# A change to a kernel

A Trainium2 kernel in raw Bass. Each change is traced through the code before it is run; then its result is given, and at the end why.

## The inputs

From the reference program:

~~~python
kernel_name = 'mk_flamingo_gated_d1_seqx_r4_e39b7e'
~~~

The reference program's inputs, by name, type and shape:

~~~text
x: float32 [8, 512, 256]
ctx_1024: float32 [8, 1601, 256]
g_xattn: float32 [1]
g_ffn: float32 [1]
L0_xattn_Wq: float32 [256, 256]
L0_xattn_Wk: float32 [256, 256]
L0_xattn_Wv: float32 [256, 256]
L0_xattn_Wo: float32 [256, 256]
L0_ffn_router_w: float32 [8, 256]
L0_ffn_w1: float32 [8, 256, 1024]
L0_ffn_w2: float32 [8, 1024, 256]
~~~

## The kernel

This version passes the check below. Parts that the changes do not touch are left out, as marked.

~~~python
from contextlib import ExitStack
import concourse.bass as bass
from concourse import mybir
ALU = mybir.AluOpType
ACT = mybir.ActivationFunctionType
AX = mybir.AxisListType
F32 = mybir.dt.float32
BF16 = mybir.dt.bfloat16
I32 = mybir.dt.int32
U32 = mybir.dt.uint32
SP_ENGINE = mybir.EngineType.SP
P = 128
B, N, D = 8, 512, 256
L = 1601
H = 16
DH = D // H
E, HID = 8, 1024
EPS = 1e-5
KC = D // P
NT = N // P
LT = (L + P - 1) // P
GH = 4
G = H // GH
STEPS = G * LT
UNITS = 2 * STEPS
RING = 4
# ... lines 27 to 30 left out
KCHUNK = 4
KCOLS = [(L * i) // KCHUNK for i in range(KCHUNK + 1)]
KCMAX = max(KCOLS[i + 1] - KCOLS[i] for i in range(KCHUNK))
CHUNKS = KC + KC * KCHUNK
VF = (LT + 1) // 2
TOKENS = B * N
ROW = D + 2
BLK = 256
REGION = TOKENS + BLK
SPARE = E * REGION
NBLK = (2 * TOKENS) // BLK + E - 1
# ... lines 42 to 57 stand in the diff
        self.b, self.tail, self.cur, self.next = b, tail, cur, nxt
        has = {"tail": tail, "cur": cur, "next": nxt}
        order = [FILL_AT[s] for s in sorted(FILL_AT) if has[FILL_AT[s][0]]]
# ... lines 61 to 63 left out
        before = sum(1 for kind, _, _ in FILL_AT.values() if kind == "next")
        first = before + sum(1 for kind, _, _ in FILL_AT.values() if kind != "tail")
        if isinstance(b, int) and b < 1:
# ... lines 67 to 71 left out
    def fill(self, s):
        if s not in FILL_AT:
            return None
        kind, name, i = FILL_AT[s]
        return (name, i) if {"tail": self.tail, "cur": self.cur, "next": self.next}[kind] else None
    def made(self, name, i):
        return self.base + self.number[(name, i)] + 1
def over_batches(eng, run):
    run(Iteration(-1, tail=False, cur=False))
    run(Iteration(0, tail=False))
    with eng.Fori(1, B - 1) as b:
        run(Iteration(b))
    run(Iteration(B - 1, nxt=False))
    run(Iteration(B, cur=False, nxt=False))
def wait(eng, sem, value):
    if not (isinstance(value, int) and value <= 0):
        eng.wait_ge(sem, value)
def wait_apart(eng, sem, value, passed):
    eng.wait_ge(sem, value)
# ... lines 91 to 101 stand in the diff
                          out, routed, q_parts_dram, k_parts_dram):
    ident, tri, ones, seen, pad_row = keep["ident"], keep["tri"], keep["ones"], keep["seen"], keep["pad_row"]
    x_rows = x.rearrange("b (t p) c -> b p t c", p=P)
    out_rows = out[0:TOKENS, :].rearrange("(b t p) c -> b p t c", p=P, t=NT)
    ctx_rows = ctx_t.rearrange("b (k p) l -> b p k l", p=P)
    with ExitStack() as ctx:
        def sb(name, shape, dt=F32):
            return ctx.enter_context(nc.sbuf_tensor(name, shape, dt))
        def sem(name):
            return ctx.enter_context(nc.semaphore(name))
# ... lines 112 to 114 left out
        vz = sb("vz", [P, RING, GH, 32])
        v_ones = sb("v_ones", [P, 2, LT, H, DH + 1])
        ctx_sb = sb("ctx_sb", [P, KC, L])
        x_in = sb("x_in", [P, NT, D])
        x_t = sb("x_t", [P, KC, N])
        x2 = sb("x2", [P, NT, D])
        routed_rows = sb("routed_rows", [P, 2, NT, ROW])
        parts = sb("parts", [P, 2, 3, N], BF16)
        resid = sb("resid", [P, 2, N])
# ... lines 124 to 141 left out
        mv1 = sb("mv1", [P, NT, 2])
        rstd1 = sb("rstd1", [P, 2, NT])
        stats2 = sb("stats2", [P, NT, 6])
        mv2 = sb("mv2", [P, NT, 2])
        rstd2 = sb("rstd2", [P, 2, NT])
# ... lines 147 to 153 stand in the diff
        slot = sb("slot", [P, NT, E])
        region_at = sb("region_at", [P, E])
        first_of = sb("first_of", [P, E])
        token = sb("token", [P, NT])
        place = sb("place", [P, 2, NT], U32)
        scores = ctx.enter_context(nc.psum_tensor("scores", [P, 2 * SLOTS, N], F32))
        acc = ctx.enter_context(nc.psum_tensor("acc", [P, N], F32))
        spare = ctx.enter_context(nc.psum_tensor("spare", [P, N], F32))
        weights_in = sem("weights_in")
# ... lines 163 to 165 left out
        dve_setup = sem("dve_setup")
        stack_in = [sem(f"stack_in_{g}") for g in range(G)]
        x_loaded = sem("x_loaded")
        ctx_loaded = sem("ctx_loaded")
# ... lines 170 to 178 left out
        fill_taken = sem("fill_taken")
        high_ready = sem("high_ready")
        middle_ready = sem("middle_ready")
        parts_ready = sem("parts_ready")
# ... lines 183 to 185 left out
        rstd_step = sem("rstd_step")
        xn_ready = sem("xn_ready")
        rden_ready = sem("rden_ready")
        stats2_done = sem("stats2_done")
# ... lines 190 to 204 stand in the diff
        def _(sp):
            for g_sb, g_in in ((gx, g_xattn), (gf, g_ffn)):
                sp.dma_start(g_sb[:, :], g_in.partition_broadcast(P)).then_inc(gates_in, 16)
            def run(it):
                b = it.b
                if it.next:
                    if it.cur:
                        wait_apart(sp, fill_taken, it.base, passed_sp)
                    sp.dma_start(x_in[:, :, :], x_rows[b + 1]).then_inc(x_loaded, 16)
                    sp.dma_start(ctx_sb[:, :, :], ctx_rows[b + 1]).then_inc(ctx_loaded, 16)
                    if isinstance(b, int) and b < 0:
                        for w_sb, w in ((wq_sb, wq_t), (wk_sb, wk_t), (wv_sb, wv_t), (wo_sb, wo_t), (router_sb, router_t)):
                            sp.dma_start(w_sb[:, :, :], w.rearrange("(k p) n -> p k n", p=P)).then_inc(weights_in, 16)
                if it.cur:
                    wait(sp, scores_ready, b * UNITS)
                    load_stacks(3)
                if it.tail:
                    sp.dma_start(x2[:, :, :], x_rows[b - 1]).then_inc(x2_loaded, 16)
                    sp.wait_ge(fill_taken, it.made("out_proj", 1))
                    sp.dma_start(out_rows[b - 1], x2[:, :, :]).then_inc(x2_stored, 16)
                if it.next:
                    if it.cur:
                        for g in range(G):
                            sp.wait_ge(stack_in[g], (b + 1) * LOADS)
                    for c in range(CHUNKS):
                        sp.wait_ge(parts_ready, (b + 1) * CHUNKS + c + 1)
                        if c < KC:
                            sp.dma_start(q_parts_dram[:, c * P:(c + 1) * P, :].rearrange("s p n -> p s n"),
                                         parts[:, c % 2, :, :]).then_inc(parts_stored[c % 2], 16)
                        else:
                            m, i = (c - KC) // KCHUNK, (c - KC) % KCHUNK
                            n = KCOLS[i + 1] - KCOLS[i]
                            sp.dma_start(k_parts_dram[:, m * P:(m + 1) * P, KCOLS[i]:KCOLS[i + 1]].rearrange("s p n -> p s n"),
                                         parts[:, c % 2, :, 0:n]).then_inc(parts_stored[c % 2], 16)
                    for half in range(2):
                        wait_apart(sp, parts_stored[half], (b + 2) * (CHUNKS // 2) * 16, passed_sp)
                    for g in range(G - 1):
                        if it.cur:
                            sp.wait_ge(scores_ready, b * UNITS + (g + 1) * 2 * LT)
# ... lines 244 to 250 stand in the diff
                    heads = slice(g * GH * DH, (g + 1) * GH * DH)
                    sp.dma_start(q_stack[rows, g, :, :], q_parts_dram[Q_PART[blk], heads, :].rearrange(
                        "(h c) n -> c h n", c=DH)).then_inc(stack_in[g], 16)
                    sp.dma_start(k_stack[rows, g, :, :], k_parts_dram[K_PART[blk], heads, :].rearrange(
                        "(h c) n -> c h n", c=DH)).then_inc(stack_in[g], 16)
            over_batches(sp, run)
        @block.tensor
        def _(pe):
            pe.wait_ge(constants, 1)
            def fill(it, name, i):
# ... lines 261 to 267 stand in the diff
                    if i == 0 and isinstance(b, int) and b < 0:
                        pe.wait_ge(weights_in, N_WEIGHTS * 16)
                    for k in range(KC):
                        mm = pe.matmul(spare[:, :], wq_sb[:, k, i * P:(i + 1) * P], x_t[:, k, :],
                                       start=(k == 0), stop=(k == KC - 1))
                elif name == "k":
                    if i == 0:
                        pe.wait_ge(ctx_loaded, (b + 2) * 16)
                    m, c = i // KCHUNK, i % KCHUNK
                    for k in range(KC):
                        mm = pe.matmul(spare[:, 0:KCOLS[c + 1] - KCOLS[c]], wk_sb[:, k, m * P:(m + 1) * P],
                                       ctx_sb[:, k, KCOLS[c]:KCOLS[c + 1]], start=(k == 0), stop=(k == KC - 1))
                elif name == "v":
                    for lt in range(2 * i, min(2 * i + 2, LT)):
                        r = rows_of(lt)
                        for k in range(KC):
                            mm = pe.matmul(spare[0:r, (lt % 2) * D:(lt % 2 + 1) * D], ctx_sb[:, k, lt * P:lt * P + r],
                                           wv_sb[:, k, :], start=(k == 0), stop=(k == KC - 1))
                elif name == "o_turn":
# ... lines 287 to 292 left out
                elif name == "out_proj":
                    for t in (2 * i, 2 * i + 1):
                        for k in range(KC):
# ... lines 296 to 302 stand in the diff
                    for t in range(NT):
                        for k in range(KC):
# ... lines 305 to 311 stand in the diff
            def unit_scores(b, s, p):
                u = 2 * s + p
                g, lt = s // LT, s % LT
                if lt == 0 and p == 0:
                    pe.wait_ge(stack_in[g], (b + 1) * LOADS)
                wait(pe, exp_done, b * UNITS + (u - SLOTS + 1 if u >= SLOTS else (-1, 0, -2)[u]))
# ... lines 318 to 322 left out
            def weigh(b, s):
                lt = s % LT
                r = rows_of(lt)
                pe.wait_ge(vz_ready, b * STEPS + s + 1)
                if lt == 0:
                    wait(pe, acc_taken, b * G + s // LT)
# ... lines 329 to 332 left out
            def run(it):
                for s in range(STEPS):
                    if it.cur:
                        unit_scores(it.b, s, 0)
                    if it.fill(s):
                        fill(it, *it.fill(s))
                    if it.cur:
                        unit_scores(it.b, s, 1)
                    if s >= 2 and it.cur:
                        weigh(it.b, s - 2)
                    if s < 2 and it.tail:
                        weigh(it.b - 1, STEPS + s - 2)
            over_batches(pe, run)
        @block.scalar
        def _(act):
            act.wait_ge(gates_in, 32)
            act.activation(tgx[:, :], gx[:, :], ACT.Tanh).then_inc(tanh_ready, 1)
            act.activation(tgf[:, :], gf[:, :], ACT.Tanh).then_inc(tanh_ready, 1)
            def take(it, name, i):
                b = it.b
                if name in ("q", "k"):
                    c = i if name == "q" else KC + i
                    n = N if name == "q" else KCOLS[i % KCHUNK + 1] - KCOLS[i % KCHUNK]
                    act.wait_ge(fill_ready, it.made(name, i))
                    wait(act, parts_stored[c % 2], ((b + 1) * (CHUNKS // 2) + c // 2) * 16)
                    act.activation(parts[:, c % 2, 0, 0:n], spare[:, 0:n], ACT.Copy,
                                   scale=D ** -0.5 if name == "q" else 1.0).then_inc(high_ready, 1)
                elif name == "v":
                    act.wait_ge(fill_ready, it.made(name, i))
                    if i == 0 and (not isinstance(b, int) or b > 0):
                        act.wait_ge(vz_ready, b * STEPS)
                    m = min(2, LT - 2 * i)
                    r = rows_of(2 * i) if m == 1 else P
                    act.copy(v_ones[0:r, (b + 1) % 2, 2 * i:2 * i + m, :, 0:DH],
                             spare[0:r, 0:m * D].rearrange("p (t h c) -> p t h c", t=m, h=H)).then_inc(fill_taken, 1)
                elif name == "logits":
                    act.wait_ge(fill_taken, it.made("logits", 0))
                    act.activation(prob[:, 1, :, :], prob[:, 0, :, :], ACT.Exp).then_inc(route_exp, 1)
            def run(it):
                b = it.b
                for s in range(STEPS):
# ... lines 374 to 379 left out
                    for p in range(2):
# ... lines 381 to 384 left out
                        if p == 0:
                            wait(act, pv_done, b * STEPS + s - RING + 1)
                        for j in (2 * p, 2 * p + 1):
                            e = act.activation(probs[0:r, s % RING, j, :], scores[0:r, 2 * (u % SLOTS) + j % 2, :],
                                               ACT.Exp, bias=negmax[0:r, u % 4, j % 2:j % 2 + 1],
                                               accum_out=z[0:r, s % RING, j:j + 1])
                        e.then_inc(exp_done, 1)
            over_batches(act, run)
        @block.vector
        def _(dve):
# ... lines 395 to 400 stand in the diff
                dve.memset(first_of[:, e:e + 1], float(E - e))
            dve.wait_ge(tanh_ready, 2)
            dve.wait_ge(constants, 1)
            def bc(ap):
# ... lines 405 to 415 stand in the diff
                if name in ("x_turn", "attn_turn", "row_turn"):
                    to = {"x_turn": x_t, "attn_turn": attn_t, "row_turn": row_t}[name]
                    dve.tensor_copy(to[:, i, :], spare[:, :]).then_inc(fill_taken, 1)
                elif name in ("q", "k"):
                    c = i if name == "q" else KC + i
                    n = N if name == "q" else KCOLS[i % KCHUNK + 1] - KCOLS[i % KCHUNK]
                    dve.wait_ge(high_ready, (b + 1) * CHUNKS + c + 1)
                    dve.scalar_tensor_tensor(out=resid[:, c % 2, 0:n], in0=spare[:, 0:n],
                                             scalar=D ** -0.5 if name == "q" else 1.0, in1=parts[:, c % 2, 0, 0:n],
                                             op0=ALU.mult, op1=ALU.subtract).then_inc(fill_taken, 1)
                elif name == "o_turn":
                    of = spare[:, :].rearrange("p (t j c) -> p t j c", t=NT, j=GH)
                    dve.reciprocal(rden[:, :, :], of[:, :, :, DH]).then_inc(rden_ready, 1)
                    dve.wait_ge(rden_ready, b * G + i + 1 if i < G - 1 else b * G)
                    dve.tensor_tensor(attn[:, :, i * GH * DH:(i + 1) * GH * DH].rearrange("p t (j c) -> p t j c", j=GH),
                                      of[:, :, :, 0:DH], rden[:, :, :].unsqueeze(3).to_broadcast([P, NT, GH, DH]),
                                      ALU.mult).then_inc(fill_taken, 1)
                elif name == "out_proj":
                    if i == 0:
                        dve.wait_ge(x2_loaded, b * 16)
                    view = x2[:, 2 * i:2 * i + 2, :].rearrange("p t c -> p (t c)")
                    dve.scalar_tensor_tensor(out=view, in0=spare[:, :], scalar=tgx[:, 0:1], in1=view,
# ... lines 438 to 480 stand in the diff
                dve.reciprocal(rz[0:r, s % RING, :], z[0:r, s % RING, :]).then_inc(rz_ready, 1)
            def take_acc(b, g):
                dve.wait_ge(pv_done, b * STEPS + (g + 1) * LT)
                dve.tensor_copy(o_acc[:, :], acc[:, :]).then_inc(acc_taken, 1)
            def run(it):
                b = it.b
                for s in range(STEPS):
                    for p in range(2):
                        if it.cur:
# ... lines 490 to 492 left out
                            dve.tensor_reduce(negmax[0:r, u % 4, :], scores[0:r, 2 * (u % SLOTS):2 * (u % SLOTS) + 2, :],
                                              AX.X, ALU.max, negate=True).then_inc(negmax_ready, 1)
                        if p == 0 and s == 2 and it.tail:
                            take_acc(b - 1, G - 1)
                        if p == 0 and it.cur and s in (LT + 2, 2 * LT + 2, 3 * LT + 2):
                            take_acc(b, s // LT - 1)
                        if p == 1 and s == 0 and it.tail:
                            reciprocals(b - 1, STEPS - 1)
                        if p == 1 and s > 0 and it.cur:
                            reciprocals(b, s - 1)
# ... lines 503 to 528 stand in the diff
            dve.wait_ge(dve_setup, 2)
            over_batches(dve, run)
        @block.gpsimd
        def _(pool):
            pool.memset(ident[:, :], 0.0).then_inc(keep["built"], 1)
            pool.memset(tri[:, :], 1.0).then_inc(keep["built"], 1)
            pool.memset(ones[:, :], 1.0).then_inc(keep["built"], 1)
            pool.memset(pad_row[:, 0:D + 1], 0.0).then_inc(keep["built"], 1)
            pool.iota(token[:, :], pattern=[[P, NT]], base=0, channel_multiplier=1,
                      allow_small_or_imprecise_dtypes=True).then_inc(keep["built"], 1)
            pool.iota(pad_row[:, D + 1:D + 2].bitcast(U32), pattern=[[0, 1]], base=TOKENS,
                      channel_multiplier=1).then_inc(keep["built"], 1)
            pool.wait_ge(keep["built"], 6)
            pool.affine_select(out=ident[:, :], in_=ident[:, :], compare_op=ALU.not_equal, fill=1.0, base=0,
                               pattern=[[-1, P]], channel_multiplier=1).then_inc(keep["built"], 1)
            pool.affine_select(out=tri[:, :], in_=tri[:, :], compare_op=ALU.is_gt, fill=0.0, base=0,
# ... lines 545 to 562 stand in the diff
                pool.wait_ge(rz_ready, b * STEPS + s + 1)
                wait(pool, pv_done, b * STEPS + s - RING + 1)
                pool.tensor_tensor(vz[0:r, s % RING, :, 0:DH + 1], v_ones[0:r, b % 2, lt, g * GH:(g + 1) * GH, :],
                                   rz[0:r, s % RING, :].unsqueeze(2).to_broadcast([r, GH, DH + 1]),
                                   ALU.mult).then_inc(vz_ready, 1)
            def run(it):
                b = it.b
                for s in range(STEPS):
                    if s == 0 and it.cur:
                        pool.wait_ge(fill_taken, it.base)
                    if it.cur and s >= 1:
# ... lines 574 to 607 stand in the diff
    HB = BLK // P
    w1_rows = w1.rearrange("e (k p) h -> e p k h", p=P)
    w2_rows = w2.rearrange("e (k p) c -> e p k c", p=P)
    MIDDLE = NBLK - 5
    assert MIDDLE % 2 == 0
    with ExitStack() as ctx:
        def sb(name, shape, dt=F32):
            return ctx.enter_context(nc.sbuf_tensor(name, shape, dt))
        def psum(name, shape):
            return ctx.enter_context(nc.psum_tensor(name, shape, F32))
        def sem(name):
            return ctx.enter_context(nc.semaphore(name))
# ... lines 620 to 646 left out
        plan_step = sem("plan_step")
# ... lines 648 to 654 left out
        gates_taken = sem("gates_taken")
        hidden_ready = sem("hidden_ready")
        gelu_done = sem("gelu_done")
# ... lines 658 to 664 stand in the diff
            run(2, 0, False)
            with eng.Fori(0, MIDDLE // 2) as i:
                run(i * 2 + 3, 1, False)
# ... lines 668 to 671 left out
        def _(sp):
            sp.wait_ge(plan_ready, 1)
            with sp.Fori(0, E) as e:
                at = nc.values_load(plan[0:1, 2, bass.ds(e, 1)], engines=[SP_ENGINE], min_val=0, max_val=SPARE)
                for half in range(HB):
                    sp.dma_start(routed[bass.ds(at + half * P, P), :], pad_row[:, :]).then_inc(pads_in, 16)
            for half in range(HB):
                sp.dma_start(routed[SPARE + half * P:SPARE + (half + 1) * P, :], pad_row[:, :]).then_inc(pads_in, 16)
            sp.wait_ge(pads_in, (E + 1) * HB * 16)
            def load(j, slot):
                e = nc.values_load(plan[0:1, 0, bass.ds(j, 1)], engines=[SP_ENGINE], min_val=0, max_val=E - 1)
                at = nc.values_load(plan[0:1, 1, bass.ds(j, 1)], engines=[SP_ENGINE], min_val=0, max_val=SPARE)
# ... lines 684 to 691 stand in the diff
            with sp.Fori(0, (NBLK - 3) // 2) as i:
                load(i * 2 + 2, 0)
                load(i * 2 + 3, 1)
            load(NBLK - 1, (NBLK - 1) % 2)
        @block.tensor
        def _(pe):
            pe.wait_ge(numbers, 1)
            pe.matmul(ps_count[:, 0:E], ones[:, :], seen[:, :], start=True, stop=True).then_inc(counted, 1)
            def turn(j, slot):
                pe.wait_ge(rows_in[slot], (j // 2 + 1) * 16)
                wait(pe, rows_taken, j)
# ... lines 703 to 707 left out
            def first(j, slot):
                pe.wait_ge(rows_taken, j + 1)
                pe.wait_ge(w1_in[slot], (j // 2 + 1) * 16)
                for h in range(HC):
                    if h % 2 == 0:
                        wait(pe, gelu_done, (j - 1) * (HC // 2) + h // 2 + 1)
# ... lines 714 to 717 left out
                    if h % 2:
                        mm.then_inc(hidden_ready, 1)
            def second(j, slot, half):
                if half == 0:
                    pe.wait_ge(w2_in[slot], (j // 2 + 1) * 16)
                    pe.wait_ge(gelu_done, (j + 1) * (HC // 2))
                    wait(pe, scaled, (j - 1) * HB)
# ... lines 725 to 727 left out
                mm.then_inc(y_ready, 1)
# ... lines 729 to 741 left out
        def _(act):
            def run(j, slot, last):
                for q in range(HC // 2):
                    act.wait_ge(hidden_ready, j * (HC // 2) + q + 1)
                    if q == 0:
                        wait(act, y_ready, (j - 1) * HB)
                    act.activation(hidden[:, slot, 2 * q:2 * q + 2, :].rearrange("p h n -> p (h n)"), ps_hidden[:, q, :],
                                   ACT.Gelu).then_inc(gelu_done, 1)
            run(0, 0, False)
# ... lines 751 to 757 stand in the diff
            dve.wait_ge(numbers, 1)
            dve.wait_ge(counted, 1)
            chain(dve.tensor_copy(count[:, :], ps_count[:, 0:E]))
            chain(dve.tensor_scalar(count_up[:, :], count[:, :], float(BLK - 1), None, ALU.add))
            chain(dve.tensor_scalar(blocks_i[:, :], count_up[:, :], BLK.bit_length() - 1, None, ALU.logical_shift_right))
            chain(dve.tensor_copy(blocks_of[:, :], blocks_i[:, :]))
            chain(dve.tensor_tensor_scan(last_of[:, :], ones_e[:, :], blocks_of[:, :], 0.0, ALU.mult, ALU.add))
            chain(dve.tensor_tensor(past[:, :, :], number[:, :].unsqueeze(2).to_broadcast([P, NBLK, E]),
# ... lines 766 to 783 left out
            def take_gates(j, slot):
                wait(dve, added, (j - 1) * HB * 16)
                dve.wait_ge(rows_in[slot], (j // 2 + 1) * 16)
                dve.tensor_copy(gate_token[:, slot, :, :], rows[:, slot, :, D:ROW]).then_inc(gates_taken, 1)
            def scale(j, slot, half):
                dve.wait_ge(y_ready, (j + 1) * HB)
                dve.tensor_scalar(result[:, slot, half, :], ps_y[:, slot, half * D:(half + 1) * D],
                                  gate_token[:, slot, half, 0:1], None, ALU.mult).then_inc(scaled, 1)
            def run(j, slot, last):
                if not last:
                    take_rows(j + 1, 1 - slot)
                for half in range(HB):
                    if half == 0:
                        dve.wait_ge(gates_taken, j)
                        wait(dve, added, (j - 2) * HB * 16)
# ... lines 799 to 806 left out
            for half in range(HB):
                if half == 0:
                    dve.wait_ge(gates_taken, NBLK)
                    wait(dve, added, (NBLK - 2) * HB * 16)
                scale(NBLK - 1, (NBLK - 1) % 2, half)
        @block.gpsimd
        def _(pool):
            pool.iota(number[:, :], pattern=[[1, NBLK]], base=0, channel_multiplier=0,
                      allow_small_or_imprecise_dtypes=True).then_inc(numbers, 1)
            def add(j, slot):
                for half in range(HB):
                    pool.wait_ge(scaled, j * HB + half + 1)
                    if not (isinstance(j, int) and j == 0 and half == 0):
                        wait_apart(pool, added, (j * HB + half) * 16, passed_pool)
                    pool.indirect_dma_start(
                        out=out, out_offset=bass.IndirectOffsetOnAxis(gate_token[:, slot, half, 1:2].bitcast(U32), 0),
                        in_=result[:, slot, half, :], in_offset=None, compute_op=ALU.add).then_inc(added, 16)
            add(0, 0)
            over_blocks(pool, lambda j, slot, last: add(j, slot))
            pool.wait_ge(added, NBLK * HB * 16)
def flamingo_block(nc, x, ctx_t, g_xattn, g_ffn, wq_t, wk_t, wv_t, wo_t, router_t, w1, w2, out):
# ... lines 828 to 830 left out
    with ExitStack() as ctx:
        keep = {name: ctx.enter_context(nc.sbuf_tensor(name, [P, n], F32))
                for name, n in (("ident", P), ("tri", P), ("ones", P), ("seen", E), ("pad_row", ROW))}
        keep["built"] = ctx.enter_context(nc.semaphore("built"))
# ... lines 835 to 864 left out
~~~

## The check

Each version is built for the chip and then run in the instruction-level simulator with its race detector on. The run must end, and the outputs must be finite and agree with the reference within bounds. A version can fail by a data race, a semaphore race, a deadlock, NaN or inf, wrong values, a read of memory that it has not written, or a refusal by the build. The simulator fills memory that was never written with NaN and refuses most reads of bytes that still belong to an earlier tile.

## Change 1, to the kernel above

~~~diff
--- before.py
+++ after.py
@@ -42,16 +42,14 @@
 LOADS = 16 * 2 * BLOCKS
 FILL_AT = {
     3: ("tail", "o_turn", 3), 4: ("tail", "attn_turn", 0), 5: ("tail", "attn_turn", 1),
-    6: ("tail", "out_proj", 0), 7: ("tail", "out_proj", 1),
-    9: ("next", "x_turn", 0), 10: ("next", "x_turn", 1),
-    11: ("tail", "row_turn", 0), 12: ("tail", "row_turn", 1), 13: ("tail", "logits", 0),
-    14: ("next", "q", 0), 15: ("next", "q", 1),
-    16: ("cur", "o_turn", 0),
-    17: ("next", "k", 0), 18: ("next", "k", 1), 19: ("tail", "prefix", 0),
-    20: ("next", "k", 2), 22: ("next", "k", 3), 24: ("next", "k", 4), 26: ("next", "k", 5),
-    28: ("next", "k", 6), 29: ("cur", "o_turn", 1), 31: ("next", "k", 7),
-    33: ("next", "v", 0), 35: ("next", "v", 1), 37: ("next", "v", 2), 39: ("next", "v", 3),
-    41: ("next", "v", 4), 42: ("cur", "o_turn", 2), 44: ("next", "v", 5), 46: ("next", "v", 6),
+    6: ("tail", "out_proj", 0), 7: ("tail", "out_proj", 1), 9: ("next", "v", 0), 11: ("next", "v", 1),
+    13: ("next", "v", 2), 14: ("tail", "row_turn", 0), 15: ("next", "v", 3), 16: ("cur", "o_turn", 0),
+    17: ("tail", "row_turn", 1), 19: ("tail", "logits", 0),
+    20: ("next", "x_turn", 0), 21: ("next", "x_turn", 1), 22: ("next", "q", 0), 24: ("next", "q", 1),
+    25: ("next", "k", 0), 27: ("next", "k", 1), 28: ("next", "k", 2), 29: ("cur", "o_turn", 1),
+    30: ("next", "k", 3), 32: ("next", "k", 4), 34: ("next", "k", 5), 36: ("next", "k", 6),
+    37: ("tail", "prefix", 0), 38: ("next", "k", 7), 40: ("next", "v", 4), 42: ("cur", "o_turn", 2),
+    44: ("next", "v", 5), 47: ("next", "v", 6),
 }
 class Iteration:
     def __init__(self, b, tail=True, cur=True, nxt=True):
@@ -91,11 +89,16 @@
     eng.sem_inc(passed, 1)
 class Chain:
     def __init__(self, eng, sem, before):
-        self.eng, self.sem, self.n = eng, sem, before
+        self.eng, self.sem, self.n, self.any = eng, sem, before, False
     def __call__(self, ins):
-        self.n = self.n + 1
+        self.n, self.any = self.n + 1, True
         ins.then_inc(self.sem, 1)
-        self.eng.wait_ge(self.sem, self.n)
+    def settle(self):
+        if self.any:
+            self.eng.wait_ge(self.sem, self.n)
+def in_turn(chain, steps):
+    chain.settle()
+    next(steps, None)
 def rows_of(lt):
     return min(P, L - lt * P)
 def attention_and_routing(nc, keep, x, ctx_t, g_xattn, g_ffn, wq_t, wk_t, wv_t, wo_t, router_t,
@@ -147,7 +150,8 @@
         minus_half = sb("minus_half", [P, NT])
         prob = sb("prob", [P, 3, NT, E])
         one_hot = sb("one_hot", [P, 2, NT, E])
-        tmp = sb("tmp", [P, NT, E])
+        tmp = sb("tmp", [P, 2, NT, E])
+        zero = sb("zero", [P, 1])
         top = sb("top", [P, 8, NT])
         chosen = sb("chosen", [P, NT, E])
         seen_at = sb("seen_at", [P, NT, E])
@@ -190,15 +194,17 @@
         mv2_ready = sem("mv2_ready")
         rstd2_step = sem("rstd2_step")
         rows_ready = sem("rows_ready")
+        logits_max = sem("logits_max")
         route_exp = sem("route_exp")
         route_step = sem("route_step")
-        chosen_ready = sem("chosen_ready")
         place_step = sem("place_step")
-        routed_out = sem("routed_out")
+        rows_out = sem("rows_out")
         x2_stored = sem("x2_stored")
-        pads_stored = sem("pads_stored")
+        centred1 = sem("centred1")
+        centred2 = sem("centred2")
+        rows1_ready = sem("rows1_ready")
         passed_sp, passed_dve, passed_pool = (sem(f"passed_{e}") for e in ("sp", "dve", "pool"))
-        PLACE_STEPS = 2 * 5 + 1
+        ROUTE_STEPS, PLACE_STEPS = 26, 6
         block = ctx.enter_context(nc.Block())
         N_WEIGHTS = 5
         @block.sync
@@ -244,7 +250,7 @@
                         load_stacks(g)
                 if it.tail:
                     sp.wait_ge(x2_stored, b * 16)
-                    wait_apart(sp, rows_ready, b, passed_sp)
+                    wait_apart(sp, rows_ready, 2 * b, passed_sp)
             def load_stacks(g):
                 for blk in range(BLOCKS):
                     rows = slice(blk * DH, (blk + 1) * DH)
@@ -261,7 +267,7 @@
                 b = it.b
                 wait(pe, fill_taken, it.made(name, i) - 1)
                 if name == "x_turn":
-                    pe.wait_ge(xn_ready, b + 2)
+                    pe.wait_ge(xn_ready, 2 * (b + 2))
                     for t in range(NT):
                         mm = pe.transpose(spare[:, t * P:(t + 1) * P], x_in[:, t, i * P:(i + 1) * P], ident[:, :])
                 elif name == "q":
@@ -296,7 +302,7 @@
                             mm = pe.matmul(spare[:, (t % 2) * D:(t % 2 + 1) * D], attn_t[:, k, t * P:(t + 1) * P],
                                            wo_sb[:, k, :], start=(k == 0), stop=(k == KC - 1))
                 elif name == "row_turn":
-                    pe.wait_ge(rows_ready, b)
+                    pe.wait_ge(rows_ready, 2 * b)
                     for t in range(NT):
                         mm = pe.transpose(spare[:, t * P:(t + 1) * P], routed_rows[:, 0, t, i * P:(i + 1) * P], ident[:, :])
                 elif name == "logits":
@@ -305,7 +311,7 @@
                             mm = pe.matmul(spare[:, t * E:(t + 1) * E], row_t[:, k, t * P:(t + 1) * P],
                                            router_sb[:, k, :], start=(k == 0), stop=(k == KC - 1))
                 else:
-                    pe.wait_ge(chosen_ready, b)
+                    pe.wait_ge(route_step, b * ROUTE_STEPS)
                     pe.matmul(spare[:, 0:NT * E], tri[:, :], chosen[:, :, :], start=True, stop=False)
                     mm = pe.matmul(spare[:, 0:NT * E], ones[:, :], seen_at[:, :, :], start=False, stop=True)
                 mm.then_inc(fill_ready, 1)
@@ -395,6 +401,7 @@
             dve.memset(vz[:, :, :, :], 0.0)
             dve.memset(v_ones[:, :, :, :, :], 1.0)
             dve.memset(minus_half[:, :], -0.5)
+            dve.memset(zero[:, :], 0.0)
             dve.memset(seen[:, :], 0.0).then_inc(dve_setup, 1)
             for e in range(E):
                 dve.memset(region_at[:, e:e + 1], float(e * REGION))
@@ -405,11 +412,16 @@
                 return ap.unsqueeze(2).to_broadcast([P, NT, E])
             def pick(chain, k, values, free):
                 chain(dve.tensor_reduce(top[:, k, :], values, AX.X, ALU.max))
-                chain(dve.tensor_tensor(tmp[:, :, :], values, bc(top[:, k, :]), ALU.is_equal))
-                chain(dve.tensor_tensor(tmp[:, :, :], tmp[:, :, :],
+                yield
+                chain(dve.tensor_tensor(tmp[:, 0, :, :], values, bc(top[:, k, :]), ALU.is_equal))
+                yield
+                chain(dve.tensor_tensor(tmp[:, 0, :, :], tmp[:, 0, :, :],
                                         first_of[:, :].unsqueeze(1).to_broadcast([P, NT, E]), ALU.mult))
-                chain(dve.tensor_reduce(top[:, free, :], tmp[:, :, :], AX.X, ALU.max))
-                chain(dve.tensor_tensor(one_hot[:, k, :, :], tmp[:, :, :], bc(top[:, free, :]), ALU.is_equal))
+                yield
+                chain(dve.tensor_reduce(top[:, free, :], tmp[:, 0, :, :], AX.X, ALU.max))
+                yield
+                chain(dve.tensor_tensor(one_hot[:, k, :, :], tmp[:, 0, :, :], bc(top[:, free, :]), ALU.is_equal))
+                yield
             def take(it, name, i):
                 b = it.b
                 dve.wait_ge(fill_ready, it.made(name, i))
@@ -438,43 +450,60 @@
                                              op0=ALU.mult, op1=ALU.add).then_inc(fill_taken, 1)
                 elif name == "logits":
                     lg = spare[:, 0:NT * E].rearrange("p (t e) -> p t e", t=NT)
-                    chain = Chain(dve, route_step, (b - 1) * ROUTE_STEPS)
-                    chain(dve.tensor_reduce(top[:, 7, :], lg, AX.X, ALU.max))
+                    dve.tensor_reduce(top[:, 7, :], lg, AX.X, ALU.max).then_inc(logits_max, 1)
+                    dve.wait_ge(logits_max, b)
                     dve.tensor_tensor(prob[:, 0, :, :], lg, bc(top[:, 7, :]), ALU.subtract).then_inc(fill_taken, 1)
                 elif name == "prefix":
-                    chain = Chain(dve, place_step, (b - 1) * PLACE_STEPS)
                     dve.tensor_tensor(slot[:, :, :], spare[:, 0:NT * E].rearrange("p (t e) -> p t e", t=NT),
                                       region_at[:, :].unsqueeze(1).to_broadcast([P, NT, E]), ALU.add).then_inc(fill_taken, 1)
-                    dve.wait_ge(fill_taken, it.made("prefix", 0))
-                    for k in range(2):
-                        chain(dve.tensor_tensor(tmp[:, :, :], slot[:, :, :], one_hot[:, k, :, :], ALU.mult))
-                        chain(dve.tensor_reduce(top[:, 6, :], tmp[:, :, :], AX.X, ALU.add))
-                        chain(dve.tensor_copy(place[:, k, :], top[:, 6, :]))
-                        chain(dve.tensor_copy(routed_rows[:, k, :, D].unsqueeze(2), top[:, 4 + k, :].unsqueeze(2)))
-                        chain(dve.tensor_copy(routed_rows[:, k, :, D + 1].bitcast(U32).unsqueeze(2), token[:, :].unsqueeze(2)))
-                    chain(dve.tensor_scalar(token[:, :], token[:, :], float(N), None, ALU.add))
-            def route(b):
+            def route(b, chain):
                 dve.wait_ge(route_exp, b)
-                chain = Chain(dve, route_step, (b - 1) * ROUTE_STEPS + 1)
                 chain(dve.tensor_reduce(top[:, 6, :], prob[:, 1, :, :], AX.X, ALU.add))
+                yield
                 chain(dve.reciprocal(top[:, 7, :], top[:, 6, :]))
+                yield
                 chain(dve.tensor_tensor(prob[:, 0, :, :], prob[:, 1, :, :], bc(top[:, 7, :]), ALU.mult))
-                pick(chain, 0, prob[:, 0, :, :], 2)
-                chain(dve.tensor_scalar(tmp[:, :, :], one_hot[:, 0, :, :], -2.0, None, ALU.mult))
-                chain(dve.tensor_tensor(prob[:, 2, :, :], prob[:, 0, :, :], tmp[:, :, :], ALU.add))
-                pick(chain, 1, prob[:, 2, :, :], 3)
+                yield
+                yield from pick(chain, 0, prob[:, 0, :, :], 2)
+                chain(dve.tensor_scalar(tmp[:, 0, :, :], one_hot[:, 0, :, :], -2.0, None, ALU.mult))
+                yield
+                chain(dve.tensor_tensor(prob[:, 2, :, :], prob[:, 0, :, :], tmp[:, 0, :, :], ALU.add))
+                yield
+                yield from pick(chain, 1, prob[:, 2, :, :], 3)
                 chain(dve.tensor_tensor(top[:, 6, :], top[:, 0, :], top[:, 1, :], ALU.add))
+                yield
                 chain(dve.reciprocal(top[:, 7, :], top[:, 6, :]))
+                yield
                 chain(dve.tensor_scalar(top[:, 7, :], top[:, 7, :], tgf[:, 0:1], None, ALU.mult))
-                for k in range(2):
-                    chain(dve.tensor_tensor(top[:, 4 + k, :], top[:, k, :], top[:, 7, :], ALU.mult))
+                yield
+                chain(dve.tensor_tensor(top[:, 4:6, :], top[:, 0:2, :],
+                                        top[:, 7, :].unsqueeze(1).to_broadcast([P, 2, NT]), ALU.mult))
+                yield
                 chain(dve.tensor_tensor(chosen[:, :, :], one_hot[:, 0, :, :], one_hot[:, 1, :, :], ALU.add))
+                yield
                 chain(dve.tensor_copy(seen_at[:, 0, :], seen[:, :]))
+                yield
                 for t in range(1, NT):
                     chain(dve.tensor_tensor(seen_at[:, t, :], seen_at[:, t - 1, :], chosen[:, t - 1, :], ALU.add))
-                dve.tensor_tensor(seen[:, :], seen_at[:, NT - 1, :], chosen[:, NT - 1, :], ALU.add).then_inc(chosen_ready, 1)
-                dve.wait_ge(chosen_ready, b)
-            ROUTE_STEPS = 1 + 3 + 5 + 2 + 5 + 3 + 2 + 1 + 1 + (NT - 1)
+                    yield
+                chain(dve.tensor_tensor(seen[:, :], seen_at[:, NT - 1, :], chosen[:, NT - 1, :], ALU.add))
+                yield
+            def place_rows(it, chain):
+                dve.wait_ge(fill_taken, it.made("prefix", 0))
+                chain(dve.tensor_tensor(tmp[:, :, :, :], slot[:, :, :].unsqueeze(1).to_broadcast([P, 2, NT, E]),
+                                        one_hot[:, :, :, :], ALU.mult))
+                yield
+                chain(dve.tensor_reduce(top[:, 6:8, :], tmp[:, :, :, :], AX.X, ALU.add))
+                yield
+                chain(dve.tensor_copy(place[:, :, :], top[:, 6:8, :]))
+                yield
+                chain(dve.tensor_copy(routed_rows[:, :, :, D], top[:, 4:6, :]))
+                yield
+                chain(dve.tensor_copy(routed_rows[:, :, :, D + 1].bitcast(U32),
+                                      token[:, :].unsqueeze(1).to_broadcast([P, 2, NT])))
+                yield
+                chain(dve.tensor_scalar(token[:, :], token[:, :], float(N), None, ALU.add))
+                yield
             def reciprocals(b, s):
                 r = rows_of(s % LT)
                 dve.wait_ge(exp_done, b * UNITS + 2 * s + 2)
@@ -503,26 +532,35 @@
                         f = it.fill(s)
                         if f and f[0] != "v" and p == (f[0] in ("q", "k")):
                             take(it, *f)
-                        if p == 1 and it.next and 2 <= s < 2 + NT:
-                            t = s - 2
+                        if p == 1 and it.tail and s == 7:
+                            dve.wait_ge(fill_taken, it.made("out_proj", 1))
+                        if p == 1 and it.tail and s in (8, 9):
+                            for t in range(2 * (s - 8), 2 * (s - 8) + 2):
+                                dve.bn_stats(stats2[:, t, :], x2[:, t, :]).then_inc(stats2_done, 1)
+                        if p == 1 and it.tail and s == 10:
+                            wait_apart(dve, stats2_done, b * NT, passed_dve)
+                            for t in range(NT):
+                                dve.bn_aggr(mv2[:, t, :], stats2[:, t, :]).then_inc(mv2_ready, 1)
+                        if p == 0 and it.next and 10 <= s < 10 + NT:
+                            t = s - 10
                             if t == 0:
                                 dve.wait_ge(x_loaded, (b + 2) * 16)
                             dve.bn_stats(stats1[:, t, :], x_in[:, t, :]).then_inc(stats_done, 1)
-                        if p == 1 and it.next and s == 6:
+                        if p == 1 and it.next and s == 14:
                             wait_apart(dve, stats_done, (b + 2) * NT, passed_dve)
                             for t in range(NT):
                                 dve.bn_aggr(mv1[:, t, :], stats1[:, t, :]).then_inc(mv_ready, 1)
-                        if p == 1 and it.tail and s == 7:
-                            dve.wait_ge(fill_taken, it.made("out_proj", 1))
-                        if p == 1 and it.tail and s in (7, 8):
-                            for t in range(2 * (s - 7), 2 * (s - 7) + 2):
-                                dve.bn_stats(stats2[:, t, :], x2[:, t, :]).then_inc(stats2_done, 1)
-                        if p == 0 and it.tail and s == 9:
-                            wait_apart(dve, stats2_done, b * NT, passed_dve)
-                            for t in range(NT):
-                                dve.bn_aggr(mv2[:, t, :], stats2[:, t, :]).then_inc(mv2_ready, 1)
-                        if p == 0 and it.tail and s == 15:
-                            route(b)
+                        if it.tail and s == 22 and p == 0:
+                            routing = Chain(dve, route_step, (b - 1) * ROUTE_STEPS)
+                            route_steps = route(b, routing)
+                        if it.tail and 22 <= s < 22 + ROUTE_STEPS // 2:
+                            in_turn(routing, route_steps)
+                        if it.tail and s == 38 and p == 0:
+                            routing.settle()
+                            placing = Chain(dve, place_step, (b - 1) * PLACE_STEPS)
+                            place_steps = place_rows(it, placing)
+                        if it.tail and 38 <= s < 38 + PLACE_STEPS // 2:
+                            in_turn(placing, place_steps)
             dve.wait_ge(dve_setup, 1)
             dve.wait_ge(dve_setup, 1)
             dve.drain().then_inc(dve_setup, 1)
@@ -545,18 +583,16 @@
                                pattern=[[1, P]], channel_multiplier=-1).then_inc(keep["built"], 1)
             pool.wait_ge(keep["built"], 8)
             pool.drain().then_inc(constants, 1)
-            pool.dma_start(out[TOKENS:TOKENS + P, :], pad_row[:, 0:D]).then_inc(pads_stored, 16)
+            pool.dma_start(out[TOKENS:TOKENS + P, :], pad_row[:, 0:D]).then_inc(rows_out, 16)
             pool.wait_ge(dve_setup, 2)
-            def normalise(mv, rstd, step, before, src, dsts, ready):
+            def one_over_deviation(mv, rstd, step, before):
                 pool.tensor_scalar(rstd[:, 0, :], mv[:, :, 1], EPS, None, ALU.add).then_inc(step, 1)
                 pool.wait_ge(step, before + 1)
                 pool.tensor_tensor(rstd[:, 1, :], rstd[:, 0, :], minus_half[:, :], ALU.pow).then_inc(step, 1)
-                wait_apart(pool, step, before + 2, passed_pool)
-                for dst in dsts:
-                    for t in range(NT):
-                        ins = pool.tensor_scalar(dst[:, t, 0:D], src[:, t, :], mv[:, t, 0:1], rstd[:, 1, t:t + 1],
-                                                 ALU.subtract, ALU.mult)
-                ins.then_inc(ready, 1)
+                pool.wait_ge(step, before + 2)
+            def by_row(op, out, in0, factor, half):
+                t = slice(2 * half, 2 * half + 2)
+                return pool.tensor_tensor(out[:, t, 0:D], in0[:, t, 0:D], factor[:, t].unsqueeze(2).to_broadcast([P, 2, D]), op)
             def weigh_values(b, s):
                 g, lt = s // LT, s % LT
                 r = rows_of(lt)
@@ -574,34 +610,52 @@
                         weigh_values(b, s - 1)
                     if it.tail and s == 0:
                         weigh_values(b - 1, STEPS - 1)
-                    if it.next and s == 7:
+                    if it.tail and s == 11:
+                        wait_apart(pool, mv2_ready, b * NT, passed_pool)
+                        one_over_deviation(mv2, rstd2, rstd2_step, (b - 1) * 2)
+                        pool.wait_ge(rows_out, (b - 1) * 2 * NT * 16 + 16)
+                    if it.tail and s in (11, 12):
+                        by_row(ALU.subtract, routed_rows[:, 1, :, :], x2, mv2[:, :, 0], s - 11).then_inc(centred2, 1)
+                    if it.tail and s in (12, 13):
+                        pool.wait_ge(centred2, 2 * b)
+                        by_row(ALU.mult, routed_rows[:, 0, :, :], routed_rows[:, 1, :, :], rstd2[:, 1, :], s - 12).then_inc(rows_ready, 1)
+                    if it.tail and s in (14, 15):
+                        pool.wait_ge(rows_ready, 2 * b)
+                        by_row(ALU.mult, routed_rows[:, 1, :, :], routed_rows[:, 1, :, :], rstd2[:, 1, :], s - 14).then_inc(rows1_ready, 1)
+                    if it.next and s == 15:
                         wait_apart(pool, mv_ready, (b + 2) * NT, passed_pool)
-                        normalise(mv1, rstd1, rstd_step, (b + 1) * 2, x_in, [x_in], xn_ready)
-                    if it.tail and s == 9:
-                        wait_apart(pool, mv2_ready, b * NT, passed_pool)
-                        normalise(mv2, rstd2, rstd2_step, (b - 1) * 2, x2,
-                                  [routed_rows[:, 1, :, :], routed_rows[:, 0, :, :]], rows_ready)
+                        one_over_deviation(mv1, rstd1, rstd_step, (b + 1) * 2)
+                    if it.next and s in (16, 17):
+                        by_row(ALU.subtract, x_in, x_in, mv1[:, :, 0], s - 16).then_inc(centred1, 1)
+                    if it.next and s in (18, 19):
+                        pool.wait_ge(centred1, 2 * (b + 2))
+                        by_row(ALU.mult, x_in, x_in, rstd1[:, 1, :], s - 18).then_inc(xn_ready, 1)
+                    f = it.fill(s - 1) if s else None
+                    if f and f[0] in ("q", "k"):
+                        name, i = f
+                        c = i if name == "q" else KC + i
+                        n = N if name == "q" else KCOLS[i % KCHUNK + 1] - KCOLS[i % KCHUNK]
+                        pool.wait_ge(middle_ready, (b + 1) * CHUNKS + c + 1)
+                        pool.tensor_tensor(parts[:, c % 2, 2, 0:n], resid[:, c % 2, 0:n], parts[:, c % 2, 1, 0:n],
+                                           ALU.subtract).then_inc(parts_ready, 1)
                     f = it.fill(s)
                     if f and f[0] in ("q", "k"):
                         name, i = f
                         c = i if name == "q" else KC + i
                         n = N if name == "q" else KCOLS[i % KCHUNK + 1] - KCOLS[i % KCHUNK]
-                        wait_apart(pool, fill_taken, it.made(name, i), passed_pool)
-                        pool.tensor_copy(parts[:, c % 2, 1, 0:n], resid[:, c % 2, 0:n]).then_inc(middle_ready, 1)
-                        pool.wait_ge(middle_ready, (b + 1) * CHUNKS + c + 1)
-                        pool.tensor_tensor(parts[:, c % 2, 2, 0:n], resid[:, c % 2, 0:n], parts[:, c % 2, 1, 0:n],
-                                           ALU.subtract).then_inc(parts_ready, 1)
-                    if it.tail and 21 <= s < 21 + 2 * NT:
-                        k, t = (s - 21) // NT, (s - 21) % NT
-                        if s == 21:
+                        pool.wait_ge(fill_taken, it.made(name, i))
+                        pool.tensor_tensor(parts[:, c % 2, 1, 0:n], resid[:, c % 2, 0:n], zero[:, 0:1].to_broadcast([P, n]),
+                                           ALU.add).then_inc(middle_ready, 1)
+                    if it.tail and STEPS - 2 * NT <= s:
+                        k, t = (s - STEPS + 2 * NT) // NT, (s - STEPS + 2 * NT) % NT
+                        if s == STEPS - 2 * NT:
+                            pool.wait_ge(rows1_ready, 2 * b)
                             wait_apart(pool, place_step, b * PLACE_STEPS, passed_pool)
                         pool.indirect_dma_start(
                             out=routed, out_offset=bass.IndirectOffsetOnAxis(place[:, k, t:t + 1], 0),
-                            in_=routed_rows[:, k, t, :], in_offset=None).then_inc(routed_out, 16)
-                    if it.tail and s == STEPS - 5:
-                        pool.wait_ge(routed_out, b * 2 * NT * 16)
+                            in_=routed_rows[:, k, t, :], in_offset=None).then_inc(rows_out, 16)
             over_batches(pool, run)
-            pool.wait_ge(pads_stored, 16)
+            pool.wait_ge(rows_out, B * 2 * NT * 16 + 16)
 def experts(nc, keep, w1, w2, routed, out):
     ident, ones, seen, pad_row = keep["ident"], keep["ones"], keep["seen"], keep["pad_row"]
     HC = HID // P
@@ -658,7 +712,7 @@
         y_ready = sem("y_ready")
         scaled = sem("scaled")
         added = sem("added")
-        passed_pool = sem("passed_in_experts")
+        passed_sp, passed_pool = (sem(f"passed_in_experts_{e}") for e in ("sp", "pool"))
         block = ctx.enter_context(nc.Block())
         def over_blocks(eng, run):
             run(1, 1, False)
@@ -684,8 +738,11 @@
                 wait(sp, rows_taken, j - 1)
                 wait(sp, gates_taken, j - 1)
                 sp.dma_start(rows[:, slot, :, :], routed[bass.ds(at, BLK), :].rearrange("(h p) c -> p h c", p=P)).then_inc(rows_in[slot], 16)
-                wait(sp, y_ready, (j - 1) * HB)
+                if not isinstance(j, int) or j > 1:
+                    wait_apart(sp, hidden_ready, (j - 1) * (HC // 2), passed_sp)
                 sp.dma_start(w1_sb[:, slot, :, :], w1_rows[e]).then_inc(w1_in[slot], 16)
+                if not isinstance(j, int) or j > 1:
+                    wait_apart(sp, y_ready, (j - 1) * HB, passed_sp)
                 sp.dma_start(w2_sb[:, slot, :, :], w2_rows[e]).then_inc(w2_in[slot], 16)
             load(0, 0)
             load(1, 1)
@@ -751,7 +808,10 @@
             over_blocks(act, run)
         @block.vector
         def _(dve):
-            chain = Chain(dve, plan_step, 0)
+            steps = Chain(dve, plan_step, 0)
+            def chain(ins):
+                steps(ins)
+                steps.settle()
             chain(dve.memset(ones_e[:, :], 1.0))
             for e in range(E):
                 chain(dve.memset(region_of[:, e:e + 1], float(e * REGION)))
~~~

### Trace

1. The hunks, in order.
   - `FILL_AT`: new step numbers. The fills "v" 0 to 3 move to steps 9 to 15, ahead of "x_turn" (20), "q" (22) and "k" (25). Touches `spare`, `ctx_sb`, `wv_sb`, `v_ones`, `fill_ready`, `fill_taken`.
   - `Chain`: the wait moves to `settle`; `in_turn` is new.
   - Buffers: `tmp` becomes [P,2,NT,E]; `zero` is new.
   - Semaphores: `logits_max`, `rows_out`, `centred1`, `centred2`, `rows1_ready` are new; `chosen_ready`, `routed_out`, `pads_stored` go; `ROUTE_STEPS, PLACE_STEPS = 26, 6`.
   - SP and PE waits: `rows_ready` 2*b, `xn_ready` 2*(b+2), `route_step` b*ROUTE_STEPS.
   - DVE: `zero` memset; `pick` and `route` become generators; `place_rows` is new; statistics move to steps 8 to 14.
   - Pool: `normalise` is split into `by_row` pieces; the third part of q/k moves one step later; scatters move to the last 8 steps.
   - Experts: separate waits for the w1 and w2 loads; `passed_sp`; a local `chain` on DVE.

2. Fill order, first trip. `over_batches` starts with `Iteration(-1, tail=False, cur=False)`, so only "next" fills run. In ascending step order these are v0 (9), v1 (11), v2 (13), v3 (15), x_turn 0 (20), x_turn 1 (21), q0 (22), and so on. PE's first fill is therefore v0. Its preamble is `wait(pe, fill_taken, it.made(name, i) - 1)`, which asks only for earlier fills. The only earlier PE wait is `pe.wait_ge(constants, 1)`, which Pool raises after its own setup.

3. Does anything order the ctx load before v0? SP writes `ctx_sb` with `.then_inc(ctx_loaded, 16)`. PE's wait on it sits in `elif name == "k": if i == 0: pe.wait_ge(ctx_loaded, (b + 2) * 16)`, now reached at step 25. The "v" branch, printed whole, goes straight to `pe.matmul(spare[...], ctx_sb[:, k, lt * P:lt * P + r], wv_sb[:, k, :], ...)`. At b=-1 the wait for 16 comes 16 steps after the first read. The Trainium skill's DMA page says the landed data is known only from the full completion count. No fill before v0 depends on x or ctx. The suspicion stands: an unordered DMA write and PE read of `ctx_sb`.

4. The weights have the same problem. `pe.wait_ge(weights_in, N_WEIGHTS * 16)` is in "q", i == 0, b < 0, now at step 22. `wv_sb` is read at step 9 with nothing before it. SP issues the weights after x and the ctx tensor, which is 128*2*1601*4 = 1,639,424 bytes, so they land later still.

5. Steady trips. At b=3, SP reloads `ctx_sb` after `fill_taken >= it.base`. All "v" fills of the previous trip are counted there (v6 is at 47), so the overwrite is ordered after old reads. The new read of v0 at step 9 again has no `ctx_loaded` wait of its own, and so in every trip with "next".

6. Writers of `v_ones`. DVE does `dve.memset(v_ones[...], 1.0)`; Act does `act.copy(v_ones[0:r, (b + 1) % 2, ...])` after `fill_ready`. Earlier the v fills followed x_turn, which DVE took after its setup, and that ordered the two. Now at b=-1 the v0 copy waits only for `fill_ready`, whose chain is PE and `constants`. Act's lines 374 to 379 are left out and may hold a wait, so this is left as a possible second race. Re-use of a half is sound: `act.wait_ge(vz_ready, b * STEPS)` covers the last Pool read of that half.

7. Route count. Increments by hand: 3 (sum, reciprocal, mult), 5 (`pick` 0) makes 8, 2 makes 10, 5 (`pick` 1) makes 15, 3 makes 18, `top[:, 4:6]` 19, `chosen` 20, `seen_at` 0 21, t = 1..3 24, `seen` 25. The total is 25, while `ROUTE_STEPS` is 26. `next(steps, None)` swallows the 26th call (steps 22 to 34, twice each).

8. Does the missing one matter? `logits` now increments `logits_max`, not `route_step`. PE at step 37 has `pe.wait_ge(route_step, b * ROUTE_STEPS)`: at b=1 it needs 26, and 25 is reached. DVE then stands in `take` for "prefix" at `dve.wait_ge(fill_ready, it.made(name, i))`, which needs PE. The next `route_step` increment lies in trip b=2 on DVE. That is a deadlock in trip 1, well after trip -1.

9. `place_rows`: product, sum, `place`, column D, column D+1, token make 6, equal to `PLACE_STEPS`, over steps 38 to 40 twice each. `routing.settle()` precedes it. Pool waits for `b * PLACE_STEPS` at step 44. `tmp` and `top[:, 6:8]` are free by then. This closes.

10. Pool rows. `centred2` gets two increments per trip and is awaited at 2*b before the multiplies; `rows_ready` is awaited at 2*b before `routed_rows[:, 1]` is overwritten in place, so its readers are done. Re-use of `routed_rows` against the old scatters: `pool.wait_ge(rows_out, (b - 1) * 2 * NT * 16 + 16)` counts 8 scatters of 16 plus the pad store, all of them. `x_in` follows `centred1` in the same way, and x_turn waits for `xn_ready` at 2*(b+2), which is 2 at b=-1. Closed.

11. `zero` is written by DVE before its `dve_setup` increments and read by Pool after `pool.wait_ge(dve_setup, 2)`, with a drain between. Pool touches no PSUM in the new lines. Parts: `middle_ready` is awaited one step later, before `parts_ready`; the next DVE write of that `resid` half is two chunks on, and the closest q/k fills are a step apart (27, 28), with the pending subtraction placed before the new copy. SP's per-chunk waits are unchanged. DVE's own re-use of `resid` was not followed further.

12. Experts. Block j's w1 load waits for `hidden_ready` (j-1)*4, every first product through block j-2, which used that slot. The w2 load waits for `y_ready` (j-1)*2, likewise. The local `chain` keeps a wait after each step. Closed.

13. Weighing. Two certain faults stand. The reads of `ctx_sb` and `wv_sb` by v0 in trip -1 precede any wait on `ctx_loaded` or `weights_in`, on every schedule; the deadlock of `route_step` at 25 against 26 comes only in trip 1. The loads are issued at the start and are likely in flight as PE reads, so the race detector should speak first. The unwritten bytes could instead show as NaN, or as the hang if races are reported late. The forecast is a data race.

Verdict before the run: it fails with a data race (chance of passing: 2 in 100).

### Result

The version read memory that it had not written, or went out of bounds.

~~~text
RuntimeError: Attempt to read data for sbuf tensor ctx_sb (id: 16) accessed memory that's uninitialized
~~~

## Trying a fix

Step 3 names it: `ctx_sb` in the message is what fill "v" 0 reads at step 9, before any wait on `ctx_loaded`. Step 4's `wv_sb` is the same slip, and step 6's `v_ones` likely another; step 8's 25 against 26 is mended too.

~~~diff
--- before.py
+++ after.py
@@ -205,5 +205,5 @@
         rows1_ready = sem("rows1_ready")
         passed_sp, passed_dve, passed_pool = (sem(f"passed_{e}") for e in ("sp", "dve", "pool"))
-        ROUTE_STEPS, PLACE_STEPS = 26, 6
+        ROUTE_STEPS, PLACE_STEPS = 25, 6
         block = ctx.enter_context(nc.Block())
         N_WEIGHTS = 5
@@ -285,4 +285,8 @@
                                        ctx_sb[:, k, KCOLS[c]:KCOLS[c + 1]], start=(k == 0), stop=(k == KC - 1))
                 elif name == "v":
+                    if i == 0:
+                        pe.wait_ge(ctx_loaded, (b + 2) * 16)
+                        if isinstance(b, int) and b < 0:
+                            pe.wait_ge(weights_in, N_WEIGHTS * 16)
                     for lt in range(2 * i, min(2 * i + 2, LT)):
                         r = rows_of(lt)
@@ -355,4 +359,5 @@
             act.activation(tgx[:, :], gx[:, :], ACT.Tanh).then_inc(tanh_ready, 1)
             act.activation(tgf[:, :], gf[:, :], ACT.Tanh).then_inc(tanh_ready, 1)
+            act.wait_ge(dve_setup, 2)
             def take(it, name, i):
                 b = it.b
@@ -554,5 +559,5 @@
                             routing = Chain(dve, route_step, (b - 1) * ROUTE_STEPS)
                             route_steps = route(b, routing)
-                        if it.tail and 22 <= s < 22 + ROUTE_STEPS // 2:
+                        if it.tail and 22 <= s < 22 + (ROUTE_STEPS + 1) // 2:
                             in_turn(routing, route_steps)
                         if it.tail and s == 38 and p == 0:
~~~

PE now waits for the context of each trip and, once, for all five weights. Act waits for DVE's setup only after both tanh increments that DVE needs, so no cycle arises. `ROUTE_STEPS` at 25 matches the recounted generator, and rounding the step range up keeps step 34, where the 25th call falls. No buffer grows. The left-out lines remain the main risk, with any further race that the early stop hid. Chance of passing: 80 in 100.

The patched version passed the check.

The pass confirms that fill "v" 0 now follows the context and weight loads, and that no other checked fault stops the run; the patched version was not run on a chip. The patch cures the fault. The `v_ones` wait rested on left-out Act lines, and neither it nor the count change was tested alone. The older waits in "q" and "k" now add nothing and could go. Fill "v" 0 now waits for all five weights.

## Why change 1 failed

The rule that decides the case is the check's: memory that has not been written may as a rule not be read. In the first trip nothing had filled the buffer yet, so the early read is refused outright.

Before the change the order of the fills gave the protection: "k" 0 ran at step 17 and "v" 0 at step 33, so one wait in the "k" branch covered every later fill on PE.

A chip would be harmed as well: a later trip could read the previous batch's context.

The trace in hindsight. Steps 2 to 4 found the lines; step 13 went wrong. It said "the race detector should speak first" and assumed, without checking, that the overlap of write and read would be reported before the read of unwritten bytes. Its own facts pointed the other way: no earlier load had filled the buffer, and PE waits only for `constants`. The check names that case separately.

Step 4's "so they land later still" does not follow from the order of issue: the DMA page says that a later descriptor may finish its write before an earlier one. The missing wait on `weights_in` is a fault without it.

The deadlock of steps 7 and 8 recounts correctly, but the failing run stopped before it could show. The patched version closes it: `ROUTE_STEPS` is now 25, the number of increments that the generator makes, and 13 steps of two calls each leave room for all of them. The race of step 6 was never shown by a run. The patched version orders the two writers with `act.wait_ge(dve_setup, 2)`, which is met only after DVE's drain.

To carry over. When a schedule table is reordered, find for each loaded buffer the new first reader and check that a wait on its load comes before that reader, on its own engine or through another engine's semaphore. If that reader can run before anything has filled the buffer, the report may be an uninitialized read instead of a race.
